# A change to a kernel

A Trainium2 kernel in raw Bass. Each change is traced through the code before it is run; then its result is given, and at the end why.

## The inputs

From the reference program:

~~~python
kernel_name = 'mk_decoder_preln_d2_seqx_r8_04e0b0'
~~~

The reference program's inputs, by name, type and shape:

~~~text
x: float32 [1, 1024, 128]
ctx_768: float32 [1, 6404, 96]
mask_BxS2_bf1: bool [1, 6404]
L0_attn_qkv_w: float32 [384, 128]
L0_attn_q_norm_w: float32 [128]
L0_attn_k_norm_w: float32 [128]
L0_attn_lr_proj_w: float32 [12, 128]
L0_attn_lr_proj_b: float32 [12]
L0_attn_w0: float32 [4, 64, 32]
L0_attn_w1: float32 [4, 32, 64]
L0_attn_w2: float32 [4, 64, 32]
L0_xattn_Wq: float32 [128, 128]
L0_xattn_bq: float32 [128]
L0_xattn_Wk: float32 [96, 128]
L0_xattn_bk: float32 [128]
L0_xattn_Wv: float32 [96, 128]
L0_xattn_bv: float32 [128]
L0_xattn_Wo: float32 [128, 128]
L0_xattn_bo: float32 [128]
L0_ffn_router_w: float32 [160, 128]
L0_ffn_expert_bias: float32 [160]
L0_ffn_w_gate: float32 [160, 64, 128]
L0_ffn_w_down: float32 [160, 128, 64]
L0_ffn_w_gate_shared: float32 [64, 128]
L0_ffn_w_down_shared: float32 [128, 64]
L1_attn_in_proj_w: float32 [128, 512]
L1_attn_conv_w: float32 [256, 4]
L1_attn_conv_b: float32 [256]
L1_attn_x_proj_w: float32 [256, 40]
L1_attn_dt_proj_w: float32 [8, 256]
L1_attn_dt_proj_b: float32 [256]
L1_attn_A_log: float32 [256, 16]
L1_attn_D: float32 [256]
L1_attn_out_proj_w: float32 [256, 128]
L1_attn_ln_g: float32 [128]
L1_attn_ln_b: float32 [128]
L1_xattn_g_norm: float32 [128]
L1_xattn_Wq: float32 [128, 512]
L1_xattn_Wkv: float32 [96, 1024]
L1_xattn_null_kv: float32 [2, 64]
L1_xattn_q_scale: float32 [64]
L1_xattn_k_scale: float32 [64]
L1_xattn_Wo: float32 [512, 128]
L1_xattn_g_out: float32 [128]
L1_ffn_router_gate: float32 [8, 128]
L1_ffn_w_gate: float32 [8, 512, 128]
L1_ffn_router_up: float32 [8, 128]
L1_ffn_w_up: float32 [8, 512, 128]
L1_ffn_router_down: float32 [8, 512]
L1_ffn_w_down: float32 [8, 128, 512]
~~~

## The kernel

This version passes the check below. Parts that the changes do not touch are left out, as marked.

~~~python
import numpy as np
import concourse.bass as bass
from concourse import mybir
from contextlib import ExitStack
P = 128
TOKENS = 1024
TILES = TOKENS // P
D = 128
F32 = mybir.dt.float32
BF16 = mybir.dt.bfloat16
FP16 = mybir.dt.float16
U8 = mybir.dt.uint8
# ... lines 13 to 15 left out
AX = mybir.AxisListType
class Steps:
    def __init__(self, engine, semaphore):
        self.engine, self.semaphore, self.count, self.turn = engine, semaphore, 0, 0
# ... lines 20 to 22 left out
        self.turn, self.count = 0, self.count - counted + turns * per_turn
# ... lines 24 to 30 left out
        ins = nc.vector.bn_stats(stats[:, t, :], x[:, t, :])
    step(ins)
    for t in range(TILES):
        ins = nc.vector.bn_aggr(moments[:, t, :], stats[:, t, :])
# ... lines 35 to 38 left out
        ins = nc.vector.tensor_scalar(out[:, t, :], x[:, t, :], moments[:, t, 0:1], rstd[:, t:t + 1],
                                      ALU.subtract, ALU.mult)
    return ins
H0 = 8
Q_PARTS = (0, 0, 0, 1, 1, 2)
K_PARTS = (0, 1, 2, 0, 1, 0)
ROWS0 = 16 * len(Q_PARTS)
KV = 6404
KVT = 52
KVP = KVT * P
CTX = 96
NULL_TILE, NULL_ROW = KV // P, KV % P
def context_stage(nc, k, d):
    with ExitStack() as ctx:
        sb = lambda name, shape, dt=F32: ctx.enter_context(nc.sbuf_tensor("p_" + name, shape, dt))
        ps = lambda name, shape: ctx.enter_context(nc.psum_tensor("p_" + name, shape, F32))
        sem = lambda name: k.semaphore("p_" + name)
# ... lines 56 to 63 left out
        zeros = sb("zeros", [P, 256])
# ... lines 65 to 75 left out
        psT = ps("T", [P, 4, 256])
        psK0, psV0 = ps("K0", [P, 512]), ps("V0", [P, 2, 256])
        ident = k.ident
        load, consts, dve = sem("load"), sem("consts"), sem("dve")
# ... lines 80 to 92 left out
        def turns(engine, body):
            with engine.Fori(0, TURNS - 1) as u:
                body(u, False)
            body(TURNS - 1, True)
        with nc.Block() as block:
# ... lines 98 to 225 left out
            def _(e):
# ... lines 227 to 283 left out
                turns(e, body)
NH, DH, DHID, CHUNK = 4, 32, 64, 256
CHUNKS = TOKENS // CHUNK
BASE_LR_INV = float(np.log(np.expm1(0.001)))
# ... lines 288 to 293 stand in the diff
        ps = lambda name, shape: ctx.enter_context(nc.psum_tensor("a_" + name, shape, F32))
        sem = lambda name: k.semaphore("a_" + name)
        keys0_loaded = sem("keys0_loaded")
        x, ident = k.x, k.ident
# ... lines 298 to 341 left out
        X = sb("X", [P, 3, DHID])
# ... lines 343 to 345 left out
        M = sb("M", [P, 3, P])
# ... lines 347 to 356 left out
        consts = sem("consts")
        dve, act = sem("dve"), sem("act")
        to_pow, from_pow = sem("to_pow"), sem("from_pow")
# ... lines 360 to 370 left out
        s_X, s_XT0 = sem("X"), sem("XT0")
# ... lines 372 to 375 left out
        with nc.Block() as block:
            @block.sync
            def _(sp):
                sp.dma_start(qkv_w[:], d.qkv_w).then_inc(load, 16)
                sp.dma_start(norm_w[:], d.qk_norm_w.partition_broadcast(P)).then_inc(load, 16)
                sp.dma_start(lr_b[:], d.lr_b.partition_broadcast(P)).then_inc(load, 16)
                sp.dma_start(fast[:], d.fast).then_inc(load, 16)
# ... lines 383 to 392 stand in the diff
                nc.gpsimd.memset(half[:], 0.5).then_inc(consts, 1)
                pool.wait_ge(consts, 2)
                powers = [(rstd[:], var[:], mhalf[:, 0:8]), (rms[:], ms[:], mhalf[:])]
                powers += [(gr[:], gn[:], half[:])] * (CHUNKS - 1)
# ... lines 397 to 406 stand in the diff
                for j in range(2):
                    e.wait_ge(s_tr, j + 1)
                    nc.scalar.activation(xnT[:, 512 * j:512 * j + 512], B[j][:], ACT.Copy).then_inc(s_xT, 1)
                for t in range(TILES):
                    e.wait_ge(s_proj, t + 1)
                    nc.scalar.activation(qkv[:, t, :], B[t][:, 0:396], ACT.Copy).then_inc(s_evac, 1)
# ... lines 413 to 418 left out
                nc.scalar.activation(le[:], la[:], ACT.Exp).then_inc(s_exp, 1)
# ... lines 420 to 425 left out
                for j in range(6):
                    e.wait_ge(s_tr3, j + 1)
                    dst = (qT, kT, vT)[j // 2]
                    nc.scalar.activation(dst[:, 512 * (j % 2):512 * (j % 2) + 512], B[j][:],
                                         ACT.Copy).then_inc(s_T3, 1)
# ... lines 431 to 685 left out
HALF = TOKENS // 2
TILES_IN_TURN = 4
def banks_in_turn(n):
    bank = [i % 3 if i < n - 1 or i % 3 else 1 for i in range(n)]
    return [(bank[i], next(b for b in range(1, n) if bank[(i - b) % n] == bank[i])) for i in range(n)]
MAX_BANKS = banks_in_turn(16)
KEY_TURNS = KVT // TILES_IN_TURN
def xattn0_stage(nc, k, d):
    with ExitStack() as ctx:
        sb = lambda name, shape, dt=F32: ctx.enter_context(nc.sbuf_tensor("x_" + name, shape, dt))
        ps = lambda name, shape: ctx.enter_context(nc.psum_tensor("x_" + name, shape, F32))
# ... lines 697 to 703 stand in the diff
        sum_rows = sb("sum_rows", [P, P])
# ... lines 705 to 707 left out
        qf, qr = sb("qf", [P, TOKENS]), sb("qr", [P, TOKENS])
# ... lines 709 to 743 stand in the diff
                for dst, src in ((wq[:], d.x0_wq), (bq[:], d.x0_bq), (wo[:], d.x0_wo),
                                 (bo[:], d.x0_bo.partition_broadcast(P)), (sum_rows[:], d.sum_rows)):
                    sp.dma_start(dst, src).then_inc(load, 16)
# ... lines 747 to 779 stand in the diff
                e.wait_ge(s_q, 2)
                nc.scalar.activation(qf[:], psE[:, 2:4, :].rearrange("p a b -> p (a b)"), ACT.Identity, bias=bq4[:],
# ... lines 782 to 810 stand in the diff
                e.wait_ge(s_xn, 1)
                for j in range(2):
                    for t in range(4):
                        ins = T.transpose(psE[:, j, P * t:P * t + P], xn[:, 4 * j + t, :], ident[:])
                    ins.then_inc(s_tr, 1)
                e.wait_ge(load, 16 * LOADS)
                for j in range(2):
                    e.wait_ge(s_xT, j + 1)
                    T.matmul(psE[:, 2 + j, :], wq[:], xnT[:, 512 * j:512 * j + 512], start=True, stop=True)\
# ... lines 820 to 905 stand in the diff
                e.wait_ge(from_pow, 1)
# ... lines 907 to 910 left out
                step(V.tensor_tensor(qr[:], qf[:], q_parts[:, 0, :], ALU.subtract))
# ... lines 912 to 943 stand in the diff
GROUPS = EXPERTS // 32
PAIRS_IN_TURN = 4
TURNS_IN_GROUP = 16 // PAIRS_IN_TURN
def moe0_stage(nc, k, d):
    with ExitStack() as ctx:
        sb = lambda name, shape, dt=F32: ctx.enter_context(nc.sbuf_tensor("f_" + name, shape, dt))
        sem = lambda name: k.semaphore("f_" + name)
        B = [ctx.enter_context(nc.psum_tensor(f"f_b{i}", [P, 512], F32)) for i in range(8)]
        x, ident = k.x, k.ident
# ... lines 953 to 959 left out
        logits, probs = sb("logits", [P, TILES, EXPERTS]), sb("probs", [P, TILES, EXPERTS])
# ... lines 961 to 965 left out
        zero = sb("zero", [1, 512])
        weights = sb("weights", [P, PAIRS_IN_TURN, 256])
# ... lines 968 to 972 left out
        load, dve, consts = sem("load"), sem("dve"), sem("consts")
        to_pow, from_pow, s_xn, s_tr, s_xT = sem("to_pow"), sem("from_pow"), sem("xn"), sem("tr"), sem("xT")
        s_logits, s_biased, s_probs = sem("logits"), sem("biased"), sem("probs")
# ... lines 976 to 984 left out
        def turns(engine, body):
            with engine.Fori(0, PAIRS // PAIRS_IN_TURN) as c:
                body(c, c * (2 * PAIRS_IN_TURN))
# ... lines 988 to 996 left out
                def body(c, n):
                    for s in range(PAIRS_IN_TURN):
                        sp.wait_ge(down_mm, n + (2 * s + 2 + DOWN0))
                        sp.dma_start(weights[:, s, :],
                                     d.f0_w[bass.ds(c * PAIRS_IN_TURN + (s + PAIRS_IN_TURN), 1)]
                                     .rearrange("a p n -> p (a n)")).then_inc(w_loaded[s], 16)
# ... lines 1003 to 1031 left out
                def body(c, n):
                    for i in range(2 * PAIRS_IN_TURN):
                        e.wait_ge(gate_mm, n + (i + 1))
                        e.wait_ge(hidden_done, n + (i - 1 + HID0))
                        nc.scalar.activation(act_out[:, i % 2, :], gate_ps[i % 2][:], ACT.Silu).then_inc(silu_done, 1)
# ... lines 1037 to 1085 left out
                def body(c, n):
                    for i in range(2 * PAIRS_IN_TURN):
                        nxt = i + 1
                        open_item(nxt // 2 % PAIRS_IN_TURN, nxt % 2, c * PAIRS_IN_TURN + nxt // 2, n + nxt,
                                  c * 16 + (16 if nxt < 2 * PAIRS_IN_TURN else 32))
                        close_item(i // 2, i % 2, n + i)
# ... lines 1092 to 1139 left out
                def body(c, n):
                    for i in range(2 * PAIRS_IN_TURN):
                        e.wait_ge(silu_done, n + (i + 1 + SILU0))
                        e.wait_ge(comb_mm, n + (i + 1))
                        e.wait_ge(down_mm, n + (i - 1 + DOWN0))
                        V.tensor_tensor(hidden[:, i % 2, :], act_out[:, i % 2, :], comb_ps[i % 2][:], ALU.mult)\
                            .then_inc(hidden_done, 1)
# ... lines 1147 to 1155 left out
def mamba_stage(nc, k, d):
    with ExitStack() as ctx:
        sb = lambda name, shape, dt=F32: ctx.enter_context(nc.sbuf_tensor("ssm_" + name, shape, dt))
        sem = lambda name: k.semaphore("ssm_" + name)
        B = [ctx.enter_context(nc.psum_tensor(f"m_b{i}", [P, TOKENS], F32)) for i in range(4)]
        x, ident = k.x, k.ident
# ... lines 1162 to 1183 left out
        zero = sb("zero", [1, 512])
# ... lines 1185 to 1190 left out
        with nc.Block() as block:
# ... lines 1192 to 1211 left out
                    nc.gpsimd.tensor_tensor(rstd[:], var[:], mhalf[:], ALU.pow).then_inc(S["from_pow"], 1)
# ... lines 1213 to 1314 left out
            def _(e):
# ... lines 1316 to 1365 left out
                with e.Fori(0, STATES) as n:
# ... lines 1367 to 1375 left out
                    for j in range(CH):
                        e.wait_ge(S["scanned"], 2 * n + (j + 1 + SCAN0))
                        e.wait_ge(S["y_mm"], 2 * n + (j - 1 + Y0))
# ... lines 1379 to 1386 left out
                xs = x[:].rearrange("p t f -> p (t f)")
                V.tensor_tensor(xs, xs, B[0][:], ALU.add).then_inc(S["added"], 1)
# ... lines 1389 to 1393 left out
M_PARTS = 2
MAX_BANKS1 = banks_in_turn(8)
def stable_norm(nc, step, x, out, top, stats, moments, var, rstd, to_pow, wait_pow):
    V = nc.vector
    step(V.tensor_reduce(top[:, 0, :], x[:], AX.X, ALU.max))
    step(V.reciprocal(top[:, 1, :], top[:, 0, :]))
    step(V.tensor_tensor(out[:], x[:], top[:, 1, :].unsqueeze(2).to_broadcast([P, TILES, D]), ALU.mult))
# ... lines 1401 to 1406 stand in the diff
        sb = lambda name, shape, dt=F32: ctx.enter_context(nc.sbuf_tensor("y_" + name, shape, dt))
        ps = lambda name, shape: ctx.enter_context(nc.psum_tensor("y_" + name, shape, F32))
        sem = lambda name: k.semaphore("y_" + name)
        x, ident = k.x, k.ident
        ROWS2 = DH1 + M_PARTS
        ks1 = sb("ks1", [P, 2, 2 * KVP], FP16)
# ... lines 1413 to 1416 left out
        probs = sb("probs", [P, TILES_IN_TURN, 2 * 512])
# ... lines 1418 to 1420 left out
        wq, wo = sb("wq", [P, INNER1]), sb("wo", [P, 4, D])
# ... lines 1422 to 1430 left out
        values = sb("values", [P, TILES_IN_TURN, P])
        zero, ones = sb("zero", [P, 512], BF16), sb("ones", [P, DH1])
        maxima = sb("maxima", [P, 2, 4, KEY_TURNS])
        running = sb("running", [P, 2, 2, 256], BF16)
        copied = xl[:].rearrange("p t f -> p (t f)").bitcast(BF16).rearrange("p (s n) -> p s n", s=2)
        copied_halves = sb("copied_halves", [P, 2, 2, 256], BF16)
        mneg, mres = sb("mneg", [P, 8]), sb("mres", [P, 8])
        mpart, mpf = sb("mpart", [P, M_PARTS, 8], FP16), sb("mpf", [P, M_PARTS, 8])
        mrow = sb("mrow", [8 * M_PARTS, P], FP16)
        o_sb, recip = xnT[:, 0:512], xnT[:, 512:1024]
        ysum = sb("ysum", [P, TILES, D])
        psE = ps("E", [P, 4, 512])
        psO = [ps(f"O{i}", [P, 512]) for i in range(2)]
        psM = ps("M", [P, 2, 512])
# ... lines 1445 to 1450 left out
        v_loaded = [sem(f"v_loaded{s}") for s in range(2)]
        LOADS = 7
        UNITS = 8
        LEAD = 2
        PRE = KEY_TURNS + LEAD
        KEYS_AT = (80, 80 * 7, 80 + 80 * 7, 160 * 7)
        PV0, MAX0, SUM0, RUN0 = 4, 1, 2, 2
        def turns(engine, body, first, last):
            for c in range(first):
                body(c)
            with engine.Fori(first, KEY_TURNS - last) as c:
                body(c)
            for c in range(KEY_TURNS - last, KEY_TURNS):
                body(c)
# ... lines 1465 to 1532 left out
                    G.tensor_tensor(rstd[:], var[:], mhalf[:], ALU.pow).then_inc(S["from_pow"], 1)
# ... lines 1534 to 1567 left out
                def put_maxima_in_rows(u):
                    e.wait_ge(S["m_tr"], u + 1)
                    if u:
                        e.wait_ge(S["m_placed"], 16 * M_PARTS * u)
                    A(mrow[:], psO[u % 2][0:8 * M_PARTS, 0:P], ACT.Copy).then_inc(S["m_row"], 1)
# ... lines 1573 to 1577 left out
                e.sem_inc(S["pre_copied"], 2)
# ... lines 1579 to 1595 left out
                    def copy_output(u):
                        e.wait_ge(S["o_mm"], u + 1)
                        if u:
                            e.wait_ge(S["y_mm"], u)
                        A(o_sb, psO[u % 2][:], ACT.Copy).then_inc(S["o_copied"], 1)
# ... lines 1601 to 1627 left out
                def maximum(u, c, qt, out, done):
                    q0 = P * qt
                    for j in range(2):
                        r = slice(DH1 * j, DH1 * j + DH1)
                        ins = T.matmul(out[:, j, :], qa[r, u, j, q0:q0 + P],
                                       ks1[r, u // 2 % 2, c * 512 + KVP * j:c * 512 + KVP * j + 512], start=True, stop=True)
                    ins.then_inc(done, 1)
# ... lines 1635 to 1645 left out
                def scores(u, tile, slot, n):
                    if n >= 2:
                        e.wait_ge(S["exped"], n - 1)
                    for j in range(2):
                        keys = slice(tile * P + KVP * j, tile * P + KVP * j + P)
                        T.matmul(psE[:, 2 * slot + j, :], ks1[:, u // 2 % 2, keys], qa[:, u, j, :], start=True, stop=False)
                        ins = T.matmul(psE[:, 2 * slot + j, :], ks2[:, u // 2 % 2, keys], qb[:, u, j, :],
                                       start=False, stop=True)
                    ins.then_inc(S["scored"], 1)
# ... lines 1655 to 1663 left out
                def place_maxima(u):
                    e.wait_ge(S["m_ready"], u + 1)
                    if u >= 2:
                        e.wait_ge(S["y_done"], u - 1)
                    T.transpose(psO[u % 2][0:8 * M_PARTS, 0:P], mpf[:].rearrange("p a b -> p (a b)"), ident[:])\
                        .then_inc(S["m_tr"], 1)
                def zeros(u, start):
                    for j in range(2):
                        ins = T.matmul(psO[u % 2][DH1 * j:DH1 * j + DH1, :], zero[:, 0:DH1], zero[:], start=start,
                                       stop=not start, skip_group_check=True)
                    return ins
# ... lines 1675 to 1684 left out
                def project(u):
                    e.wait_ge(S["on_done"], u + 1)
                    for t in range(4):
                        ins = T.matmul(psO[u % 2][:, P * t:P * t + P], o_sb[:, P * t:P * t + P], wo[:, u // 2, :],
                                       start=True, stop=True)
                    ins.then_inc(S["y_mm"], 1)
# ... lines 1691 to 1769 left out
                def take(u, c, qt, number, scores=psM[:]):
                    e.wait_ge(S["max_mm"], number + 1)
                    if u:
                        e.wait_ge(S["m_ready"], u)
                    V.tensor_reduce(maxima[:, :, qt, bass.ds(c, 1)], scores, AX.X, ALU.max).then_inc(S["max_done"], 1)
# ... lines 1775 to 1796 left out
                    V.tensor_copy(mpf[:], mpart[:]).then_inc(S["m_ready"], 1)
                def invert(u, part):
                    e.wait_ge(S["s_mm"], u + 1)
                    cols = slice(P * part, P * part + P)
                    V.reciprocal(recip[:, cols], psO[u % 2][:, cols]).then_inc(S["inverted"], 1)
                def normalise(u):
                    e.wait_ge(S["inverted"], 4 * (u + 1))
                    V.tensor_tensor(o_sb, o_sb, recip, ALU.mult).then_inc(S["on_done"], 1)
                def add_output(u):
                    e.wait_ge(S["y_mm"], u + 1)
                    ys = ysum[:, 4 * (u % 2):4 * (u % 2) + 4, :].rearrange("p t f -> p (t f)")
                    if u < 2:
                        V.tensor_copy(ys, psO[u % 2][:]).then_inc(S["y_done"], 1)
                    else:
                        e.wait_ge(S["y_done"], u - 1)
                        V.tensor_tensor(ys, ys, psO[u % 2][:], ALU.add).then_inc(S["y_done"], 1)
# ... lines 1813 to 1862 left out
def moe1_stage(nc, k, d):
    with ExitStack() as ctx:
        sb = lambda name, shape, dt=F32: ctx.enter_context(nc.sbuf_tensor("g_" + name, shape, dt))
        sem = lambda name: k.semaphore("g_" + name)
        B = [ctx.enter_context(nc.psum_tensor(f"g_b{i}", [P, 512], F32)) for i in range(8)]
        x, ident = k.x, k.ident
# ... lines 1869 to 1913 left out
        with nc.Block() as block:
# ... lines 1915 to 1923 left out
                nc.gpsimd.tensor_tensor(rstd[:], var[:], mhalf[:], ALU.pow).then_inc(S["from_pow"], 1)
# ... lines 1925 to 2012 left out
            def _(e):
# ... lines 2014 to 2016 left out
                e.sem_inc(S["y_done"], Y0)
# ... lines 2018 to 2038 left out
                def body(t, first, last):
# ... lines 2040 to 2056 left out
                    if not first:
                        e.wait_ge(S["down_mm"], t)
                        xt = x[:].rearrange("p t f -> p (t f)")[:, bass.ds((t - 1) * D, D)]
                        for ex in range(E1):
# ... lines 2061 to 2066 left out
                            else:
                                ins.then_inc(S["y_done"], 1)
                                e.wait_ge(S["y_done"], t + Y0)
# ... lines 2070 to 2079 left out
class Kernel:
    def __init__(self, nc, stack):
        self.nc = nc
        self.x = stack.enter_context(nc.sbuf_tensor("x", [P, TILES, D], F32))
        self.ident = stack.enter_context(nc.sbuf_tensor("ident_sb", [P, P], F32))
        self.mhalf = stack.enter_context(nc.sbuf_tensor("mhalf", [P, TILES], F32))
        self.keys0 = None
        self.stage, self.held = None, []
    def semaphore(self, name):
        held = self.stage.enter_context(self.nc.semaphore(name))
        self.held.append(held)
        return held
    def run(self, stage, d):
        with ExitStack() as self.stage:
            stage(self.nc, self, d)
            with self.nc.Block() as block:
                @block.gpsimd
                def _(e):
                    for held in self.held:
                        e.sem_clear(held)
        self.held = []
def decoder(nc, d):
# ... lines 2102 to 2108 stand in the diff
            k.run(stage, d)
        stored = stack.enter_context(nc.semaphore("stored"))
        with nc.Block() as block:
            @block.sync
            def _(sp):
                sp.dma_start(d.out[0].rearrange("(t p) f -> p t f", p=P), k.x[:]).then_inc(stored, 16)
                sp.wait_ge(stored, 16)
def layout(w):
# ... lines 2117 to 2142 left out
    mask = np.zeros((2, KVP), bool)
    mask[:, :KV] = w["mask_BxS2_bf1"][0]
    mask[1, KV] = True
# ... lines 2146 to 2151 stand in the diff
    a["x0_wo"] = wo.reshape(2, P, P).transpose(1, 0, 2)
    a["sum_rows"] = np.zeros((P, P), f32)
    for j in range(4):
        a["sum_rows"][32 * j + 16, 32 * j:32 * j + 32] = 1
# ... lines 2156 to 2167 left out
    for to, name in (("m_out_proj", "out_proj_w"), ("m_conv_w", "conv_w"), ("m_conv_b", "conv_b"),
                     ("m_x_proj", "x_proj_w"), ("m_dt_b", "dt_proj_b"), ("m_a_log", "A_log"), ("m_d", "D")):
# ... lines 2170 to 2201 left out
~~~

## The check

Each version is built for the chip and then run in the instruction-level simulator with its race detector on. The run must end, and the outputs must be finite and agree with the reference within bounds. A version can fail by a data race, a semaphore race, a deadlock, NaN or inf, wrong values, a read of memory that it has not written, or a refusal by the build. The simulator fills memory that was never written with NaN and refuses most reads of bytes that still belong to an earlier tile.

## Change 1, to the kernel above

~~~diff
--- before.py
+++ after.py
@@ -288,6 +288,8 @@
 NS_COEFFS = ((4.0848, -6.8946, 2.927), (3.9505, -6.3029, 2.6377), (3.7418, -5.5913, 2.3037),
              (2.8769, -3.1427, 1.2046), (2.8366, -3.0525, 1.2012))
 ROUNDS = len(NS_COEFFS)
+K_ROWS = ((0, 0), (16, 0), (32, 1), (48, 2), (64, 0), (80, 0), (96, 1))
+M_ROW0 = 112
 def ttt_stage(nc, k, d):
     with ExitStack() as ctx:
         sb = lambda name, shape, dt=F32: ctx.enter_context(nc.sbuf_tensor("a_" + name, shape, dt))
@@ -383,10 +385,12 @@
                 sp.dma_start(fast_bd[:], d.fast_bd).then_inc(load, 16)
                 sp.dma_start(w1t_bd[:], d.w1t_bd).then_inc(load, 16)
                 sp.dma_start(block_mask[:], d.block_mask).then_inc(load, 16)
-                for b, part in enumerate(K_PARTS):
-                    sp.dma_start(k.keys0[16 * b:16 * b + 16, :, :],
+                for r, part in K_ROWS:
+                    sp.dma_start(k.keys0[r:r + 16, :, :],
                                  d.k0_dram[:, part, :].rearrange("(h f) n -> f h n", f=16)).then_inc(keys0_loaded, 16)
-                sp.wait_ge(keys0_loaded, 16 * len(K_PARTS))
+                for h in range(H0):
+                    sp.dma_start(k.keys0[M_ROW0:P, h, :], d.key_ones).then_inc(keys0_loaded, 16)
+                sp.wait_ge(keys0_loaded, 16 * (len(K_ROWS) + H0))
             @block.gpsimd
             def _(pool):
                 nc.gpsimd.memset(mhalf[:], -0.5).then_inc(consts, 1)
@@ -397,10 +401,6 @@
                 for n, (out, base, exponent) in enumerate(powers):
                     pool.wait_ge(to_pow, n + 1)
                     nc.gpsimd.tensor_tensor(out, base, exponent, ALU.pow).then_inc(from_pow, 1)
-                    if n == 2:
-                        pool.wait_ge(from_pow, 3)
-                        nc.gpsimd.memset(k.keys0[ROWS0:ROWS0 + 3, :, :], 1.0).then_inc(consts, 1)
-                        pool.wait_ge(consts, 3)
             @block.scalar
             def _(e):
                 step = Steps(e, act)
@@ -697,7 +697,8 @@
         sem = lambda name: k.semaphore("x_" + name)
         x, ident = k.x, k.ident
         ks = k.keys0
-        qs = sb("qs", [ROWS0 + 3, 4, 4, HALF], BF16)
+        qs = sb("qs", [P, 4, 4, HALF], BF16)
+        qm = sb("qm", [P, 4, 2, HALF], BF16)
         wq, bq, bq4 = sb("wq", [P, P]), sb("bq", [P, 1]), sb("bq4", [P, 1])
         wo = sb("wo", [P, 2, P])
         bo = sb("bo", [P, P])
@@ -709,35 +710,61 @@
         q_parts = sb("q_parts", [P, 3, TOKENS], BF16)
         probs = sb("probs", [P, 2, 4, 512])
         values = sb("values", [P, TILES_IN_TURN, P])
-        zero = sb("zero", [P, 512])
-        maxima = sb("maxima", [P, 16, KEY_TURNS])
+        running = probs[:].rearrange("p a b n -> p (a b n)").bitcast(BF16)[:, 0:6 * 2 * CHUNK0]\
+            .rearrange("p (i j n) -> p i j n", i=6, j=2)
+        copied = sb("copied", [P, 2, 2, CHUNK0], BF16)
+        maxima = sb("maxima", [P, 4, 4, CHUNKS0 + 1])
         mneg, mres = sb("mneg", [P, 16]), sb("mres", [P, 16])
         mpart = sb("mpart", [P, 3, 16], BF16)
         mpf = sb("mpf", [P, 3, 16])
         mrow = sb("mrow", [48, P], BF16)
-        o_sb, recip, on = sb("o_sb", [P, 512]), sb("recip", [P, 512]), sb("on", [P, 512])
+        o_sb, on = sb("o_sb", [P, 512]), sb("on", [P, 512])
+        sums, recip = sb("sums", [P, 512]), sb("recip", [P, 512])
         psE = ps("E", [P, 4, 512])
         psO = ps("O", [P, 512])
         psM = [ps(f"M{i}", [P, 512]) for i in range(3)]
-        psX = psM[2]
         q_first = sem("q_first")
         load, consts, dve = sem("load"), sem("consts"), sem("dve")
         to_pow, from_pow = sem("to_pow"), sem("from_pow")
         s_xn, s_tr, s_xT, s_q, s_qf = sem("xn"), sem("tr"), sem("xT"), sem("q"), sem("qf")
         q_split, q_dram, q_stack = sem("q_split"), sem("q_dram"), sem("q_stack")
         v_loaded = [sem(f"v_loaded{s}") for s in range(2)]
+        pre_mm, pre_copied, pre_merged = sem("pre_mm"), sem("pre_copied"), sem("pre_merged")
         scored, exped, pv = sem("scored"), sem("exped"), sem("pv")
         max_mm, max_done = sem("max_mm"), sem("max_done")
         m_ready, m_tr, m_row, m_placed = sem("m_ready"), sem("m_tr"), sem("m_row"), sem("m_placed")
-        o_mm, o_copied, s_mm, on_done, y_mm, y_done = [sem(n) for n in ("o_mm", "o_copied", "s_mm", "on_done",
-                                                                       "y_mm", "y_done")]
+        o_copied, s_mm, s_copied, inverted, on_done, y_mm, y_done = [
+            sem(n) for n in ("o_copied", "s_mm", "s_copied", "inverted", "on_done", "y_mm", "y_done")]
         LOADS = 5
         UNITS = 4
-        EXP0, PV0, MAX0 = 2, 4, 5
-        def turns(engine, body):
-            with engine.Fori(0, KEY_TURNS - 1) as c:
-                body(c, False)
-            body(KEY_TURNS - 1, True)
+        PAIRS = 8 * CHUNKS0
+        EARLY = PAIRS // 4
+        LEAD = 12
+        PLACE_AT, SUMS_AT, OUTPUT_AT = 46, 2, 20
+        INVERT_AT = (4, 8, 10, 12)
+        def kinds_in_tile(u, t):
+            if u == UNITS - 1:
+                return {SUMS_AT: ["sums"], OUTPUT_AT: ["output"]}.get(t, [])
+            kinds = ["max"] * (3 if t in ((12, 24, 36) if u == 0 else (6, 14, 28, 36, 41)) else 2)
+            if t == PLACE_AT:
+                kinds[-1] = "place"
+            if u and t == SUMS_AT:
+                kinds[-1] = "sums"
+            if u and t == OUTPUT_AT:
+                kinds[-1] = "output"
+            return kinds
+        in_tile = {}
+        entry, pair = EARLY + LEAD + 1, PAIRS + LEAD
+        for u in range(UNITS):
+            for t in range(TILES0):
+                for kind in kinds_in_tile(u, t):
+                    if kind == "max" and pair == UNITS * PAIRS:
+                        continue
+                    in_tile.setdefault((u, t), []).append((kind, entry, pair // PAIRS, pair % PAIRS))
+                    entry, pair = entry + 1, pair + (kind == "max")
+        LAST_ENTRY = entry
+        def pair_place(pair):
+            return pair // 8, pair // 4 % 2, pair % 4
         with nc.Block() as block:
             @block.sync
             def _(sp):
@@ -747,33 +774,50 @@
                 sp.wait_ge(q_split, 1)
                 sp.dma_start(d.q0_dram, q_parts[:]).then_inc(q_dram, 16)
                 sp.wait_ge(q_dram, 16)
+                sp.wait_ge(consts, 2)
                 for u in range(UNITS):
                     hg, qh = u // 2, u % 2
-                    for b, part in enumerate(Q_PARTS):
-                        sp.dma_start(qs[16 * b:16 * b + 16, u, :, :],
-                                     d.q0_dram[64 * hg:64 * hg + 64, part, HALF * qh:HALF * qh + HALF]
-                                     .rearrange("(h f) n -> f h n", f=16)).then_inc(q_stack if u else q_first, 16)
+                    src = lambda part: d.q0_dram[64 * hg:64 * hg + 64, part, HALF * qh:HALF * qh + HALF]\
+                        .rearrange("(h f) n -> f h n", f=16)
+                    odd = lambda part: d.q0_dram[64 * hg:64 * hg + 64, part, HALF * qh:HALF * qh + HALF]\
+                        .rearrange("(h two f) n -> two f h n", f=16, two=2)[1]
+                    for b, part in enumerate(QM_PARTS):
+                        r = 64 + 16 * b
+                        sp.dma_start(qm[r:r + 16, u, :, :], odd(part)).then_inc(q_stack if u else q_first, 16)
+                    for r, part in QS_ROWS:
+                        sp.dma_start(qs[r:r + 16, u, :, :], src(part)).then_inc(q_stack if u else q_first, 16)
                 for u in range(UNITS):
                     hg = u // 2
                     sp.wait_ge(m_row, u + 1)
                     for part in range(3):
-                        r = ROWS0 + part
+                        r = M_ROW0 + part
                         sp.dma_start(qs[r:r + 1, u, :, :],
                                      mrow[16 * part:16 * part + 16, :]).then_inc(m_placed, 16)
-                    def body(c, last):
-                        for i in range(0, TILES_IN_TURN, 2):
-                            sp.wait_ge(pv, c * TILES_IN_TURN + (KVT * u + i - 2 + PV0))
-                            sp.dma_start(values[:, i:i + 2, :], d.v0_dram[:, bass.ds(c * TILES_IN_TURN + i, 2),
-                                                                          P * hg:P * hg + P]).then_inc(v_loaded[i // 2], 16)
-                    turns(sp, body)
+                    for t in range(0, TILES0, 2):
+                        g, n = LOADS_IN_UNIT * u + t // 2, min(2, TILES0 - t)
+                        before = g - 2
+                        if before >= 0:
+                            sp.wait_ge(pv, TILES0 * (before // LOADS_IN_UNIT)
+                                       + min(2 * (before % LOADS_IN_UNIT) + 2, TILES0))
+                        i = 2 * (g % 2)
+                        sp.dma_start(values[:, i:i + n, :], d.v0_dram[:, t:t + n, P * hg:P * hg + P])\
+                            .then_inc(v_loaded[g % 2], 16)
             @block.gpsimd
             def _(e):
-                nc.gpsimd.memset(zero[:], 0.0).then_inc(consts, 1)
                 e.wait_ge(to_pow, 1)
                 nc.gpsimd.tensor_tensor(rstd[:], var[:], mhalf[:], ALU.pow).then_inc(from_pow, 1)
+                e.wait_ge(from_pow, 1)
+                for n, (cleared, value) in enumerate(((qm[64:P, :, :, :], 0.0), (qs[64:P, :, :, :], 0.0),
+                                                      (running, LOWEST), (maxima[:], LOWEST))):
+                    nc.gpsimd.memset(cleared, value).then_inc(consts, 1)
+                    e.wait_ge(consts, n + 1)
+                for u in range(UNITS):
+                    e.wait_ge(inverted, 4 * (u + 1))
+                    if u:
+                        e.wait_ge(y_mm, u)
+                    nc.gpsimd.tensor_tensor(on[:], o_sb[:], recip[:], ALU.mult).then_inc(on_done, 1)
             @block.scalar
             def _(e):
-                e.sem_inc(exped, EXP0)
                 for j in range(2):
                     e.wait_ge(s_tr, j + 1)
                     nc.scalar.activation(xnT[:, 512 * j:512 * j + 512], psE[:, j, :], ACT.Copy).then_inc(s_xT, 1)
@@ -782,29 +826,50 @@
                                      scale=0.25)
                 nc.scalar.activation(q_parts[:, 0, :], psE[:, 2:4, :].rearrange("p a b -> p (a b)"), ACT.Identity,
                                      bias=bq4[:], scale=0.25).then_inc(s_qf, 1)
-                def put_maxima_in_rows(u):
+                def put_maxima_in_rows(u, entry):
                     e.wait_ge(m_tr, u + 1)
                     if u:
                         e.wait_ge(m_placed, 48 * u)
-                    nc.scalar.activation(mrow[:], psM[0][0:48, 0:P], ACT.Copy).then_inc(m_row, 1)
-                put_maxima_in_rows(0)
-                for u in range(UNITS):
-                    def body(c, last):
-                        for i in range(TILES_IN_TURN):
-                            n = c * TILES_IN_TURN + (KVT * u + i)
-                            for g in range(2):
-                                e.wait_ge(scored, 2 * n + (g + 1))
-                                if g == 0:
-                                    e.wait_ge(pv, n + (PV0 - 1))
-                                nc.scalar.activation(probs[:, i % 2, 2 * g:2 * g + 2, :], psE[:, 2 * g:2 * g + 2, :],
-                                                     ACT.Exp).then_inc(exped, 1)
-                    turns(e, body)
-                    e.wait_ge(o_mm, u + 1)
+                    nc.scalar.activation(mrow[:], psM[2 * entry % 3][0:48, 0:P], ACT.Copy).then_inc(m_row, 1)
+                def copy_output(u):
+                    e.wait_ge(pv, TILES0 * (u + 1))
                     if u:
                         e.wait_ge(on_done, u)
                     nc.scalar.activation(o_sb[:], psO[:], ACT.Copy).then_inc(o_copied, 1)
-                    if u + 1 < UNITS:
-                        put_maxima_in_rows(u + 1)
+                def copy_sums(u, entry):
+                    e.wait_ge(s_mm, u + 1)
+                    if u:
+                        e.wait_ge(inverted, 4 * u)
+                    nc.scalar.activation(sums[:], psM[2 * entry % 3][:], ACT.Copy).then_inc(s_copied, 1)
+                for n in range(3 * EARLY):
+                    e.wait_ge(pre_mm, 2 * n + 2)
+                    if n >= 2:
+                        e.wait_ge(pre_merged, n - 1)
+                    nc.scalar.activation(copied[:, n % 2, :, :], psE[:, 2 * (n % 2):2 * (n % 2) + 2, 0:CHUNK0],
+                                         ACT.Copy).then_inc(pre_copied, 1)
+                put_maxima_in_rows(0, EARLY + 1)
+                def weights(u, t, g):
+                    n = TILES0 * u + t
+                    e.wait_ge(scored, 2 * n + (g + 1))
+                    if g == 0 and n >= 2:
+                        e.wait_ge(pv, n - 1)
+                    if n < 2:
+                        e.wait_ge(m_ready, 1)
+                    nc.scalar.activation(probs[:, n % 2, 2 * g:2 * g + 2, :], psE[:, 2 * g:2 * g + 2, :],
+                                         ACT.Exp).then_inc(exped, 1)
+                for u in range(UNITS):
+                    for t in range(TILES0):
+                        weights(u, t, 0)
+                        if u and t == 0:
+                            copy_output(u - 1)
+                        weights(u, t, 1)
+                        for kind, entry, _, _ in in_tile.get((u, t - 1), ()):
+                            if kind == "place":
+                                put_maxima_in_rows(u + 1, entry)
+                            if kind == "sums":
+                                copy_sums(u - 1, entry)
+                copy_output(UNITS - 1)
+                copy_sums(UNITS - 1, LAST_ENTRY)
             @block.tensor
             def _(e):
                 T = nc.tensor
@@ -820,86 +885,101 @@
                         .then_inc(s_q, 1)
                 e.wait_ge(q_first, 16 * len(Q_PARTS))
                 e.wait_ge(s_qf, 1)
-                def maximum(u, c, i):
-                    j, q0 = i // 4, P * (i % 4)
-                    bank, back = MAX_BANKS[i]
-                    e.wait_ge(max_done, c * 16 + (16 * KEY_TURNS * u + i - back + 1 + MAX0))
-                    T.matmul(psM[bank][:], qs[0:ROWS0, u, j, q0:q0 + P],
-                             ks[0:ROWS0, 4 * (u // 2) + j, bass.ds(c * 512, 512)], start=True, stop=True).then_inc(max_mm, 1)
-                def scores(u, tile, n, g):
-                    e.wait_ge(exped, 2 * n + (g - 1 + EXP0))
+                def maximum(u, pair, banks, done):
+                    c, h, qt = pair_place(pair)
+                    for j in range(2):
+                        r = slice(64 * j, 64 * j + 64)
+                        q = qm[r, u, h, P * qt:P * qt + P] if j else qs[r, u, 2 * h, P * qt:P * qt + P]
+                        T.matmul(banks[j], q, ks[r, 4 * (u // 2) + 2 * h + j, CHUNK0 * c:CHUNK0 * c + CHUNK0],
+                                 start=True, stop=True).then_inc(done, 1)
+                def free_banks(entry):
+                    e.wait_ge(max_done, max(2 * entry - 1, 0))
+                    return psM[2 * entry % 3], psM[(2 * entry + 1) % 3]
+                def next_maximum(u, pair, entry):
+                    maximum(u, pair, [bank[:, 0:CHUNK0] for bank in free_banks(entry)], max_mm)
+                def scores(u, t, g):
+                    n = TILES0 * u + t
+                    if n:
+                        e.wait_ge(exped, 2 * n + g - 1)
                     for j in (2 * g, 2 * g + 1):
-                        ins = T.matmul(psE[:, j, :], ks[:, 4 * (u // 2) + j, bass.ds(tile * P, P)],
-                                       qs[:, u, j, :], start=True, stop=True)
+                        ins = T.matmul(psE[:, j, :], ks[:, 4 * (u // 2) + j, P * t:P * t + P], qs[:, u, j, :],
+                                       start=True, stop=True)
                     ins.then_inc(scored, 1)
-                def weigh(u, c, n, i):
-                    e.wait_ge(exped, 2 * n + (2 + EXP0))
-                    if i % 2 == 0:
-                        e.wait_ge(v_loaded[i // 2], 16 * c + 16 * (KEY_TURNS * u + 1))
+                def weigh(u, t):
+                    n, g = TILES0 * u + t, LOADS_IN_UNIT * u + t // 2
+                    e.wait_ge(exped, 2 * n + 2)
+                    if t % 2 == 0:
+                        e.wait_ge(v_loaded[g % 2], 16 * (g // 2 + 1))
+                    if u and t == 0:
+                        e.wait_ge(o_copied, u)
+                    i = 2 * (g % 2) + t % 2
                     for j in range(4):
                         ins = T.matmul(psO[32 * j:32 * j + 32, :], values[:, i, 32 * j:32 * j + 32],
-                                       probs[:, i % 2, j, :], start=False, stop=False, skip_group_check=True)
+                                       probs[:, n % 2, j, :], start=(t == 0), stop=(t == TILES0 - 1),
+                                       skip_group_check=True)
                     ins.then_inc(pv, 1)
-                def place_maxima(u):
+                def place_maxima(u, entry):
                     e.wait_ge(m_ready, u + 1)
-                    T.transpose(psM[0][0:48, 0:P], mpf[:].rearrange("p a b -> p (a b)"), ident[:]).then_inc(m_tr, 1)
-                with e.Fori(0, KEY_TURNS) as c:
-                    for i in range(16):
-                        maximum(0, c, i)
-                place_maxima(0)
-                e.wait_ge(q_stack, 16 * (UNITS - 1) * len(Q_PARTS))
-                e.wait_ge(consts, 1)
-                def start(u):
-                    e.wait_ge(m_placed, 48 * (u + 1))
-                    if u:
-                        e.wait_ge(o_copied, u)
-                    for j in range(4):
-                        T.matmul(psO[32 * j:32 * j + 32, :], zero[:, 0:32], zero[:], start=True, stop=False,
-                                 skip_group_check=True)
-                    for g in range(2):
-                        scores(u, 0, KVT * u, g)
-                start(0)
-                for u in range(UNITS):
-                    nxt = u + 1
-                    def body(c, last):
-                        for i in range(TILES_IN_TURN):
-                            n = c * TILES_IN_TURN + (KVT * u + i)
-                            more = not (last and i == TILES_IN_TURN - 1)
-                            if more:
-                                scores(u, c * TILES_IN_TURN + (i + 1), n + 1, 0)
-                            if nxt < UNITS:
-                                maximum(nxt, c, 4 * i)
-                            if more:
-                                scores(u, c * TILES_IN_TURN + (i + 1), n + 1, 1)
-                            if nxt < UNITS:
-                                maximum(nxt, c, 4 * i + 1)
-                                maximum(nxt, c, 4 * i + 2)
-                            weigh(u, c, n, i)
-                            if nxt < UNITS:
-                                maximum(nxt, c, 4 * i + 3)
-                    turns(e, body)
-                    for j in range(4):
-                        ins = T.matmul(psO[32 * j:32 * j + 32, :], zero[:, 0:32], zero[:], start=False, stop=True,
-                                       skip_group_check=True)
-                    ins.then_inc(o_mm, 1)
+                    T.transpose(free_banks(entry)[0][0:48, 0:P], mpf[:].rearrange("p a b -> p (a b)"), ident[:])\
+                        .then_inc(m_tr, 1)
+                def sum_up(u, entry):
                     e.wait_ge(o_copied, u + 1)
-                    e.wait_ge(max_done, 16 * KEY_TURNS * min(nxt + 1, UNITS) + MAX0)
-                    T.matmul(psX[:], sum_rows[:], o_sb[:], start=True, stop=True).then_inc(s_mm, 1)
-                    if nxt < UNITS:
-                        place_maxima(nxt)
-                        start(nxt)
+                    T.matmul(free_banks(entry)[0][:], sum_rows[:], o_sb[:], start=True, stop=True).then_inc(s_mm, 1)
+                def project(u, entry):
                     e.wait_ge(on_done, u + 1)
+                    bank = free_banks(entry)[0]
                     for t in range(4):
-                        ins = T.matmul(psX[:, P * t:P * t + P], on[:, P * t:P * t + P], wo[:, u // 2, :],
+                        ins = T.matmul(bank[:, P * t:P * t + P], on[:, P * t:P * t + P], wo[:, u // 2, :],
                                        start=True, stop=True)
                     ins.then_inc(y_mm, 1)
-                    e.wait_ge(y_done, u + 1)
+                def use_banks(u, kind, entry, pair_unit, pair):
+                    if kind == "max":
+                        next_maximum(pair_unit, pair, entry)
+                    elif kind == "place":
+                        place_maxima(u + 1, entry)
+                    elif kind == "sums":
+                        sum_up(u - 1, entry)
+                    else:
+                        project(u - 1, entry)
+                for p in range(PAIRS):
+                    if p % 4 == 3:
+                        next_maximum(0, p, p // 4)
+                    else:
+                        n = 3 * (p // 4) + p % 4
+                        if n >= 2:
+                            e.wait_ge(pre_copied, n - 1)
+                        maximum(0, p, [psE[:, 2 * (n % 2) + j, 0:CHUNK0] for j in range(2)], pre_mm)
+                e.wait_ge(q_stack, 16 * (UNITS - 1) * (len(QM_PARTS) + len(QS_ROWS)))
+                next_maximum(1, 0, EARLY)
+                place_maxima(0, EARLY + 1)
+                for p in range(1, LEAD):
+                    next_maximum(1, p, EARLY + 1 + p)
+                e.wait_ge(pre_copied, 3 * EARLY)
+                e.wait_ge(m_placed, 48)
+                for g in range(2):
+                    scores(0, 0, g)
+                for u in range(UNITS):
+                    for t in range(TILES0):
+                        nu, nt = (u, t + 1) if t + 1 < TILES0 else (u + 1, 0)
+                        uses = list(in_tile.get((u, t), ()))
+                        if nu < UNITS:
+                            if nt == 0:
+                                e.wait_ge(m_placed, 48 * (nu + 1))
+                            scores(nu, nt, 0)
+                            if len(uses) == 3:
+                                use_banks(u, *uses.pop(0))
+                            scores(nu, nt, 1)
+                        if len(uses) == 2:
+                            use_banks(u, *uses.pop(0))
+                        weigh(u, t)
+                        if uses:
+                            use_banks(u, *uses.pop(0))
+                sum_up(UNITS - 1, LAST_ENTRY)
+                project(UNITS - 1, LAST_ENTRY + 1)
             @block.vector
             def _(e):
                 V = nc.vector
                 step = Steps(e, dve)
-                e.sem_inc(pv, PV0)
-                e.sem_inc(max_done, MAX0)
                 norm_statistics(nc, step, x, stats, moments, 1e-5, var[:]).then_inc(to_pow, 1)
                 e.wait_ge(load, 16 * LOADS)
                 V.tensor_scalar(bq4[:], bq[:], 0.25, None, ALU.mult)
@@ -912,32 +992,94 @@
                 step(V.tensor_copy(q_parts[:, 1, :], qr[:]))
                 step(V.tensor_tensor(qf[:], qr[:], q_parts[:, 1, :], ALU.subtract))
                 V.tensor_copy(q_parts[:, 2, :], qf[:]).then_inc(q_split, 1)
-                def finish(u):
-                    qh = u % 2
-                    e.wait_ge(s_mm, u + 1)
-                    step(V.reciprocal(recip[:], psX[:]))
-                    V.tensor_tensor(on[:], o_sb[:], recip[:], ALU.mult).then_inc(on_done, 1)
-                    e.wait_ge(y_mm, u + 1)
-                    xs = x[:, 4 * qh:4 * qh + 4, :].rearrange("p t f -> p (t f)")
-                    V.tensor_tensor(xs, xs, psX[:], ALU.add).then_inc(y_done, 1)
-                for u in range(UNITS):
-                    with e.Fori(0, KEY_TURNS) as c:
-                        for i in range(16):
-                            n = c * 16 + (16 * KEY_TURNS * u + i)
-                            e.wait_ge(max_mm, n + 1)
-                            V.tensor_reduce(maxima[:, i, bass.ds(c, 1)], psM[MAX_BANKS[i][0]][:], AX.X, ALU.max)\
-                                .then_inc(max_done, 1)
-                    e.wait_ge(max_done, 16 * KEY_TURNS * (u + 1) + MAX0)
-                    step(V.tensor_reduce(mneg[:], maxima[:], AX.X, ALU.max, negate=True))
+                taken = [0]
+                def take(u, pair, entry):
+                    c, h, qt = pair_place(pair)
+                    for j in range(2):
+                        taken[0] += 1
+                        e.wait_ge(max_mm, taken[0])
+                        V.tensor_reduce(maxima[:, 2 * h + j, qt, c:c + 1], psM[(2 * entry + j) % 3][:, 0:CHUNK0], AX.X,
+                                        ALU.max).then_inc(max_done, 1)
+                    if pair == PAIRS - 1:
+                        e.wait_ge(max_done, 2 * entry + 2)
+                        give_maxima(u)
+                def merge(n, pair):
+                    c, h, qt = pair_place(pair)
+                    e.wait_ge(pre_copied, n + 1)
+                    if n >= 6:
+                        e.wait_ge(pre_merged, n - 5)
+                    mine = running[:, 3 * h + qt, :, :]
+                    V.tensor_tensor(mine, mine, copied[:, n % 2, :, :], ALU.max).then_inc(pre_merged, 1)
+                def end_running():
+                    e.wait_ge(pre_merged, 3 * EARLY)
+                    width = CHUNK0
+                    while width > 62:
+                        width //= 2
+                        step(V.tensor_tensor(running[:, :, :, 0:width], running[:, :, :, 0:width],
+                                             running[:, :, :, width:2 * width], ALU.max))
+                    for h in range(2):
+                        ins = V.tensor_reduce(maxima[:, 2 * h:2 * h + 2, 0:3, CHUNKS0].rearrange("p j q -> p q j"),
+                                              running[:, 3 * h:3 * h + 3, :, 0:width], AX.X, ALU.max)
+                    step(ins)
+                def give_maxima(u):
+                    if u == 0:
+                        end_running()
+                    columns = maxima[:, :, :, 0:CHUNKS0 + (u == 0)]
+                    step(V.tensor_reduce(mneg[:], columns.rearrange("p j q n -> p (j q) n"), AX.X, ALU.max, negate=True))
                     step(V.tensor_copy(mpart[:, 0, :], mneg[:]))
                     step(V.tensor_tensor(mres[:], mneg[:], mpart[:, 0, :], ALU.subtract))
                     step(V.tensor_copy(mpart[:, 1, :], mres[:]))
                     step(V.tensor_tensor(mneg[:], mres[:], mpart[:, 1, :], ALU.subtract))
                     step(V.tensor_copy(mpart[:, 2, :], mneg[:]))
+                    if u:
+                        e.wait_ge(m_tr, u)
                     V.tensor_copy(mpf[:], mpart[:]).then_inc(m_ready, 1)
+                    e.wait_ge(m_ready, u + 1)
+                def pass_on(semaphore, count, entry):
+                    e.wait_ge(semaphore, count)
+                    if entry:
+                        e.wait_ge(max_done, 2 * entry)
+                    e.sem_inc(max_done, 2)
+                def add_output(u, entry):
+                    e.wait_ge(y_mm, u + 1)
+                    xs = x[:, 4 * (u % 2):4 * (u % 2) + 4, :].rearrange("p t f -> p (t f)")
+                    if u >= 2:
+                        e.wait_ge(y_done, u - 1)
+                    V.tensor_tensor(xs, xs, psM[2 * entry % 3][:], ALU.add).then_inc(y_done, 1)
+                def invert(u, part):
+                    e.wait_ge(s_copied, u + 1)
                     if u:
-                        finish(u - 1)
-                finish(UNITS - 1)
+                        e.wait_ge(on_done, u)
+                    cols = slice(P * part, P * part + P)
+                    V.reciprocal(recip[:, cols], sums[:, cols]).then_inc(inverted, 1)
+                e.wait_ge(consts, 4)
+                for p in range(PAIRS):
+                    if p % 4 == 3:
+                        take(0, p, p // 4)
+                    else:
+                        merge(3 * (p // 4) + p % 4, p)
+                take(1, 0, EARLY)
+                pass_on(m_row, 1, EARLY + 1)
+                for p in range(1, LEAD):
+                    take(1, p, EARLY + 1 + p)
+                for u in range(UNITS):
+                    for t in range(TILES0):
+                        for kind, entry, pair_unit, pair in in_tile.get((u, t), ()):
+                            if kind == "max":
+                                take(pair_unit, pair, entry)
+                            elif kind == "place":
+                                pass_on(m_row, u + 2, entry)
+                            elif kind == "sums":
+                                pass_on(s_copied, u, entry)
+                            else:
+                                add_output(u - 1, entry)
+                                pass_on(y_done, u, entry)
+                        if u and t in INVERT_AT:
+                            invert(u - 1, INVERT_AT.index(t))
+                pass_on(s_copied, UNITS, LAST_ENTRY)
+                for part in range(4):
+                    invert(UNITS - 1, part)
+                add_output(UNITS - 1, LAST_ENTRY + 1)
                 e.wait_ge(y_done, UNITS)
 EXPERTS, INTER0, TOP0, SCALE0 = 160, 64, 8, 2.5
 PAIRS = EXPERTS // 2
@@ -1401,6 +1543,11 @@
     norm_statistics(nc, step, out, stats, moments, 1e-5, var[:]).then_inc(to_pow, 1)
     wait_pow()
     step(norm_apply(nc, out, moments, rstd, out))
+CHUNK0, CHUNKS0 = 496, 13
+TILES0 = 51
+LOADS_IN_UNIT = 26
+QS_ROWS = ((0, 0), (16, 1), (32, 0), (48, 0), (64, 2), (96, 1))
+QM_PARTS = (0, 1, 0)
 LOWEST = -3e38
 def xattn1_stage(nc, k, d):
     with ExitStack() as ctx:
@@ -2102,7 +2249,7 @@
     with ExitStack() as stack:
         k = Kernel(nc, stack)
         k.run(context_stage, d)
-        with nc.sbuf_tensor("keys0", [ROWS0 + 3, H0, KVP], BF16) as k.keys0:
+        with nc.sbuf_tensor("keys0", [P, H0, KVP], BF16) as k.keys0:
             k.run(ttt_stage, d)
             k.run(xattn0_stage, d)
         for stage in (moe0_stage, mamba_stage, xattn1_stage, moe1_stage):
@@ -2146,6 +2293,8 @@
     a["mask_keys"], a["mask_sums"] = mask[0].reshape(KVT, P).T, mask[1].reshape(KVT, P).T
     a["null_k"] = np.tile(w["L1_xattn_null_kv"][0], (8, 1))
     a["null_v"] = np.tile(w["L1_xattn_null_kv"][1], (8, 1))[None]
+    a["key_ones"] = np.zeros((P - M_ROW0, KVP), bf16)
+    a["key_ones"][:3] = 1
     a["x0_wq"], a["x0_bq"], a["x0_bo"] = w["L0_xattn_Wq"], w["L0_xattn_bq"].reshape(P, 1), w["L0_xattn_bo"]
     wo = np.zeros((2, 4, 32, P), f32)
     wo[:, :, :16] = w["L0_xattn_Wo"].reshape(2, 4, 16, P)
~~~

### Trace

1. The diff, in order.
 - ttt hunks: `K_ROWS`, `M_ROW0`; seven key loads plus eight `d.key_ones` loads into `k.keys0`, counted on `keys0_loaded`; the gpsimd memset of rows 96 to 98 goes.
 - xattn0 buffers: `qs` to 128 rows, new `qm`, `running` (a view of `probs`), `copied`, `sums`, `maxima` reshaped; `zero`, `psX`, `o_mm` removed; new semaphores and the `in_tile` schedule.
 - sync: 3 `qm` and 6 `qs` loads per unit, on `q_first` or `q_stack`; unrolled `values` loads.
 - gpsimd: four memsets on `consts`; the product `on`.
 - scalar, tensor, vector: unrolled loops over `psE`, `psM`, `psO`.
 - globals `CHUNK0` to `QM_PARTS`, the `keys0` shape, and `key_ones` in the layout.

2. ttt. `sp.wait_ge(keys0_loaded, 16 * (len(K_ROWS) + H0))` is 16 * 15 = 240, and 7 + 8 loads are issued. Rows 0 to 111 come from `K_ROWS`, 112 to 127 from `key_ones`, whose 16 rows match `M_ROW0:P`. The removed memset was the third `consts` increment, and its own wait for 3 goes with it. Whether another left-out line waits for 3 cannot be seen.

3. Does the algebra pair up? `QS_ROWS` against `K_ROWS`: rows 0 q0k0, 16 q1k0, 32 q0k1, 48 q0k2, 64 q2k0, 80 zero, 96 q1k1, 112 to 114 the maxima against ones. These are the six products of the old `Q_PARTS`/`K_PARTS`. For the odd head, `qm` rows 64, 80, 96 hold q0, q1, q0 against k0, k0, k1, and rows 112 to 127 are zero. An approximate maximum only shifts the softmax, so the values hold.

4. Who writes `qs` rows 80 to 95 and 115 to 127, and `qm` 112 to 127? The gpsimd memsets of `qm[64:P]` and `qs[64:P]` are the first two `consts` increments, each followed by `e.wait_ge(consts, n + 1)`. Sync has `sp.wait_ge(consts, 2)` before any load into those rows, so clearing and loading are ordered.

5. The loads of unit 0. The loop issues, each with `.then_inc(q_stack if u else q_first, 16)`, `qm` rows 64, 80, 96, then `qs` rows 0, 16, 32, 48, 64, 96. For u = 0 that is nine DMAs, and `q_first` climbs to 144. Where is it waited for? The tensor context line, unchanged, is `e.wait_ge(q_first, 16 * len(Q_PARTS))`. `Q_PARTS = (0, 0, 0, 1, 1, 2)` is unchanged, so the wait is for 96. The old code issued six such loads, so 96 was the full count; now it is two thirds. No sync wait stands between the nine loads.

6. What follows from 96 of 144? The Trainium skill, in its DMA page, says DMA completion is not FIFO per issuing engine, that engines post their increments independently, and that an intermediate value does not tell which bytes have landed. So any mix of the nine loads' increments can meet this wait. Even if the first six complete in order, they are `qm` 64, 80, 96 and `qs` 0, 16, 32. The first `maximum(0, 0, ...)` reads `qs[0:64, 0, 0, 0:128]`, rows 48 to 63 included, which load seven writes. Nothing else orders it: `q_stack` counts only units 1 to 3, at 16 * 3 * 9 = 432, and is waited for after the pre-pass. This is a wait that different increments can meet, and behind it an unordered read of `qs`.

7. Banks of the pre-pass. Pair n uses `psE` banks 2(n%2) and the next one, and waits `pre_copied >= n - 1`, the copy of pair n-2. The copies wait `pre_mm >= 2n + 2`. `copied` slot n%2 is reused after `pre_merged >= n - 1`. There are 78 such pairs and 26 early `psM` entries, together 104. Before this, `s_qf` covers the old `psE` reads.

8. The `psM` ring. Entry e uses indices 2e and 2e+1 modulo 3; it must wait until uses through 2e-2 are done, a count of 2e-1: `max(2 * entry - 1, 0)`. Entries: 0 to 25 early, 26 the first of unit 1, 27 the placing, 28 to 38 the rest of the lead, and `in_tile` starts at 39. Every entry gives `max_done` two, by two reductions or by `pass_on`, which first waits for `2 * entry`. Vector follows the order of `in_tile`, as the tensor engine does, so the ring stays in step.

9. Is a placing reached before its maxima exist? Unit 0: 102 + 3 slots less one placing give 104 pairs, 116 to 220; unit 1 ends at pair 207, the 92nd, in tile 44, before tile 46. Unit 1: by tile 45, 92 + 5 - 2 = 95 pairs, again past 92. Unit 2 stops at pair 416 through the `continue`. No cycle appears: `m_ready` comes from vector takes earlier than the placing's `pass_on`.

10. `running` lies in `probs`: 5952 bf16 values against 8192. The first exponentials of both slots wait `m_ready` 1, which follows `end_running`. `maxima` column 13 for qt 3 and columns 0 to 12 for qt 0 to 2 hold `LOWEST`, written before `e.wait_ge(consts, 4)`.

11. Values and output. Load g waits for `pv` past the tiles of load g-2: g = 26 (unit 1, t = 0) waits for load 24, tiles 48 and 49, so `pv` 50. The last load, g = 25, has n = 1. `psO` opens with `start=(t == 0)` per quadrant after `o_copied`; the PSUM page makes a start clear only its own bank and quadrants, so four column groups in one bank stay independent. `inverted` reaches 4 per unit and guards `on`; gpsimd reads only SBUF there.

12. Space: `keys0` keeps 106496 bytes per partition; the additions are `qm` 8192 and `copied` 3968, with `zero` leaving and `sums` arriving at equal size. The printed buffers stay clear of the limit.

13. Weighing. The one fault found is the `q_first` wait of 96 against nine loads totalling 144. It precedes the first maximum, so it is met before any later schedule matter. The wait itself can be satisfied by differing sets of increments, which a semaphore check should meet first; the read of `qs` rows 48 to 63 right behind it is the data race and the next most likely report. The forecast is a failure, a semaphore race on `q_first`.

Verdict before the run: it fails with a semaphore race (chance of passing: 5 in 100).

### Result

The version failed with a semaphore race.

~~~text
SemaphoreRace: PE (I-3418) waits for semaphore $181 x_q_first >= 96, which can be met by SP (I-1823) (incremented it to 16), SP (I-1824) (incremented it to 32), SP (I-1825) (incremented it to 48), SP (I-1826) (incremented it to 64), SP (I-1827) (incremented it to 80), SP (I-1828) (incremented it to 96) and also by SP (I-1826) (incremented it to 64), SP (I-1827) (incremented it to 80), SP (I-1828) (incremented it to 96), SP (I-1829) (incremented it to 112), SP (I-1830) (incremented it to 128), SP (I-1831) (incremented it to 144): on hardware the wait may pass after either.
~~~

## Trying a fix

Steps 5 and 6 found it: the message's wait for 96 on `x_q_first` is `16 * len(Q_PARTS)`, while SP I-1823 to I-1831 are unit 0's nine loads, ending at 144. The repair must count three `QM_PARTS` and six `QS_ROWS` loads; `q_stack` already does.

~~~diff
--- before.py
+++ after.py
@@ -884,5 +884,5 @@
                     T.matmul(psE[:, 2 + j, :], wq[:], xnT[:, 512 * j:512 * j + 512], start=True, stop=True)\
                         .then_inc(s_q, 1)
-                e.wait_ge(q_first, 16 * len(Q_PARTS))
+                e.wait_ge(q_first, 16 * (len(QM_PARTS) + len(QS_ROWS)))
                 e.wait_ge(s_qf, 1)
                 def maximum(u, pair, banks, done):
~~~

The wait becomes 16 * (3 + 6) = 144, the full total of `q_first`, so every load of unit 0 must land before the first `maximum`. Nothing that sync must do before those loads depends on the tensor engine passing this line, so no deadlock arises. No space is added. The remaining risk is a second fault behind this one, in the `psM` ring, the running maxima or left-out lines; the recount of the printed waits shows none. Chance of passing: 86 in 100.

The patched version passed the check.

The pass confirms that waiting for all nine loads of unit 0 is enough, and that no second fault stood behind this one in the simulator; the patched version was not run on a chip. The patch cures the fault: the first `maximum` now follows every load that it reads. It keeps the whole change, and the loads of units 1 to 3 stay on `q_stack`. The wait also covers the loads of `qs` rows 64 and 96, which `maximum` does not read, because one semaphore counts all nine.

## Why change 1 failed

The rule comes from the message and agrees with the Trainium skill's DMA page: completion is not FIFO per issuing engine, so where loads in flight share one semaphore, a wait on it tells that a given one has landed only at their full total. In the earlier kernel six loads met the same line, and its count was the full one.

A chip's results could be wrong. Even if the first six loads land, `maximum` reads `qs[0:64, ...]`, and rows 48 to 63 come from the seventh load. The printed memset of `qs` starts at row 64, so a late load would put whatever those bytes held into the maxima (not run).

The trace in hindsight. Steps 5 and 6 decided it. Recounted, the ring and placing counts of steps 8 and 9 stand, except that step 9's 104 pairs run from 116 to 219, not "116 to 220".

Step 8, "Every entry gives `max_done` two", is false: the last entry, `LAST_ENTRY + 1`, gives none, and no wait on `max_done` comes after it. Step 12, "the additions are `qm` 8192 and `copied` 3968", is false: `maxima` also grows from 16 × 13 × 4 = 832 to 16 × 14 × 4 = 896 bytes. Its "clear of the limit" rested on no total; the pass of the patched version settles that the space suffices. Step 2's doubt about left-out `consts` waits is also settled by that pass. The data race behind the wait was not reported, and the patched version lacks it.

To carry over. When a change adds DMAs to an existing semaphore, recount the increments against every wait on it, including unchanged waits on other engines. A wait below the full total of loads in flight on its semaphore can be met by different loads.
